# A change to a kernel

A Trainium2 kernel in raw Bass. Each change is traced through the code before it is run; then its result is given, and at the end why.

## The inputs

From the reference program:

~~~python
kernel_name = 'mk_audio_tower_d1_tok_audfeat256_r4_e6fe4e'
~~~

The reference program's inputs, by name, type and shape:

~~~text
x: float32 [8, 4, 256]
L0_tok_W1: float32 [64, 4]
L0_tok_b1: float32 [64]
L0_tok_W2: float32 [64, 64]
L0_tok_b2: float32 [64]
L0_tok_W3: float32 [64, 4]
L0_tok_b3: float32 [64]
L0_tok_W4: float32 [64, 64]
L0_tok_b4: float32 [64]
L0_attn_Wq: float32 [64, 64]
L0_attn_Wk: float32 [64, 64]
L0_attn_Wv: float32 [64, 64]
L0_attn_w_mlp: float32 [32]
L0_attn_b_mlp: float32 [1]
L0_ffn_Wg: float32 [64, 8]
L0_ffn_bg: float32 [8]
L0_ffn_W1: float32 [8, 64, 256]
L0_ffn_b1: float32 [8, 256]
L0_ffn_W2: float32 [8, 256, 64]
L0_ffn_b2: float32 [8, 64]
~~~

## The kernel

This version passes the check below. Parts that the changes do not touch are left out, as marked.

~~~python
from contextlib import ExitStack
from concourse import mybir
ALU = mybir.AluOpType
ACT = mybir.ActivationFunctionType
F32 = mybir.dt.float32
BF16 = mybir.dt.bfloat16
U32 = mybir.dt.uint32
B, DIN, L = 8, 4, 256
D, E, H = 64, 8, 256
G, DG = 2, 32
T = 8
EPS = 1e-5
P = 128
PAIRS = B // 2
TOK = 2 * L
TT = TOK // P
BLOCKS = 4
SLOTS = 32
KEYS_FROM = 3
RING = 6
LAG = 3
KR = 7
KP = 3 * 3 * 4 + 3 * 3
KX = 64 + KP
WX = 128
GROUPS = 3
HT = H // P
EULER = 2.718281828459045
TOKEN_AT = [
    dict(
        pe_stack=(-20,), pe_step=(-19, -16, -13, -10, -10, -9, -9, -7), pe_out=(-6,), pe_xa=(-2,),
        pe_project=(-1,), act_stack=(-18,), act_step=(-16, -15, -15, -11, -11, -8, -7, -5), act_out=(-4,),
        act_qk=(0,), dve_step=(-18, -18, -18, -18, -13, -12, -10, -7), dve_stats=(-6,), dve_xa=(-2,),
        dve_v=(4,), pool_norm=(10,), pe_values=(3,), pe_keys=(3,), dve_norm=(-4,)),
    dict(
        pe_stack=(-46,), pe_step=(-42, -40, -39, -37, -37, -37, -36, -34), pe_out=(-30,), pe_xa=(-20,),
        pe_project=(-19,), act_stack=(-46,), act_step=(-43, -39, -37, -36, -36, -35, -34, -34),
        act_out=(-29,), act_qk=(-14,), dve_step=(-43, -40, -39, -39, -38, -38, -35, -34), dve_stats=(-29,),
        dve_xa=(-20,), dve_v=(-14,), pool_norm=(-18,), pool_inputs=(-49,), pe_values=(-16,), pe_keys=(3,),
        dve_norm=(-24,)),
    dict(
        pe_stack=(-61,), pe_step=(-60, -59, -57, -54, -52, -49, -49, -47), pe_out=(-43,), pe_xa=(-37,),
        pe_project=(-34,), act_stack=(-61,), act_step=(-58, -57, -56, -52, -49, -47, -46, -45),
        act_out=(-42,), act_qk=(-32,), dve_step=(-60, -59, -56, -54, -52, -49, -47, -45), dve_stats=(-41,),
        dve_xa=(-37,), dve_v=(-34,), pool_norm=(-46,), pe_values=(-34,), pe_keys=(0,), dve_norm=(-38,)),
    dict(
        pe_stack=(-78,), pe_step=(-73, -70, -66, -61, -59, -58, -56, -55), act_stack=(-73,),
        act_step=(-72, -71, -65, -62, -60, -59, -57, -56),
        dve_step=(-72, -70, -66, -61, -60, -59, -56, -55), pe_out=(-52,), act_out=(-53,), dve_stats=(-52,),
        pool_norm=(-73,), pe_xa=(-47,), dve_xa=(-48,), pe_project=(-46,), act_qk=(-44,), pe_values=(-44,),
        dve_v=(-44,), pe_keys=(0,), dve_norm=(-49,))]
FREED = {3: 2}
WARM_UP, WARM_STACK, WARM_STEP = 8, 3, 1
KEEP_AT = [(19, 24, 30, 34), (14, 21, 34, 36), (16, 21, 31, 35), (14, 17, 28, 34)]
ACT_TILES = [
    (1, 2, 3, 7, 1, 1, 4, 6, 2, 2, 4, 7, 2, 3, 4, 7, 1, 4, 5, 4, 7, 2, 2, 7, 5, 2, 1, 3, 7, 5, 4, 2),
    (1, 7, 1, 3, 3, 5, 4, 5, 7, 3, 1, 1, 7, 7, 1, 5, 4, 3, 7, 4, 7, 1, 1, 3, 6, 3, 1, 3, 4, 1, 2, 2),
    (1, 7, 1, 7, 5, 1, 2, 3, 1, 2, 1, 5, 5, 3, 7, 7, 4, 3, 6, 3, 5, 4, 2, 4, 1, 3, 3, 4, 2, 1, 7, 1),
    (1, 1, 7, 3, 1, 1, 1, 6, 6, 7, 5, 2, 1, 7, 4, 5, 6, 1, 4, 1, 1, 3, 5, 4, 3, 1, 2, 2, 1, 3, 6, 5)]
UNIT_AT = [
    dict(
        pe_probs=(37, 38, 40, 41), pe_attend=(42,), pe_att_t=(46,), pe_xf=(51,), pe_gate=(54,),
        pe_gates_t=(60,), pe_up=(54, 57, 59, 61, 63, 65, 67, 68), pe_down=(61, 66, 67, 76), pe_fold=(80,),
        act_exp=(35, 36, 36, 36),
        act_gelu=(54, 55, 56, 56, 58, 58, 60, 61, 65, 65, 67, 67, 68, 68, 74, 74), act_wt=(59,),
        dve_neg=(34,), dve_pt=(36, 37, 39, 41), act_weigh=(42,), dve_resid=(45,), dve_xf=(50,),
        dve_top=(56,), dve_gates=(56,), dve_prod=(65, 67, 70, 78), dve_out=(80,), pool_norm=(41,),
        pool_exp=(45,), pool_sum=(59, 61, 68, 72), dve_norm=(49,)),
    dict(
        pe_probs=(36, 37, 40, 42), pe_attend=(44,), pe_att_t=(46,), pe_xf=(50,), pe_gate=(52,),
        pe_gates_t=(55,), pe_up=(52, 54, 56, 58, 60, 63, 65, 67), pe_down=(57, 64, 68, 71), pe_fold=(78,),
        act_exp=(36, 36, 38, 38),
        act_gelu=(52, 52, 53, 53, 56, 57, 59, 59, 60, 61, 63, 66, 67, 67, 68, 68), act_wt=(56,),
        dve_neg=(36,), dve_pt=(38, 39, 41, 42), act_weigh=(46,), dve_resid=(47,), dve_xf=(49,),
        dve_top=(51,), dve_gates=(52,), dve_prod=(62, 66, 69, 73), dve_out=(78,), pool_norm=(54,),
        pool_exp=(54,), pool_sum=(60, 60, 60, 68), dve_norm=(48,)),
    dict(
        pe_probs=(37, 38, 39, 42), pe_attend=(43,), pe_att_t=(44,), pe_xf=(51,), pe_gate=(52,),
        pe_gates_t=(53,), pe_up=(52, 53, 55, 59, 61, 62, 63, 64), pe_down=(54, 62, 63, 69), pe_fold=(71,),
        act_exp=(37, 38, 39, 40),
        act_gelu=(53, 53, 54, 54, 58, 58, 59, 59, 59, 59, 60, 60, 63, 63, 64, 64), act_wt=(56,),
        dve_neg=(35,), dve_pt=(37, 38, 40, 42), act_weigh=(44,), dve_resid=(45,), dve_xf=(49,),
        dve_top=(50,), dve_gates=(50,), dve_prod=(59, 61, 64, 72), dve_out=(83,), pool_norm=(36,),
        pool_exp=(38,), pool_sum=(43, 55, 55, 57), dve_norm=(48,)),
    dict(
        pe_probs=(20, 23), pe_attend=(29,), pe_att_t=(30,), pe_xf=(32,), pe_gate=(33,), pe_gates_t=(37,),
        pe_up=(34, 36, 37, 39, 41, 43, 44, 45), pe_down=(38, 43, 44, 47), pe_fold=(52,), act_exp=(20, 20),
# ... lines 88 to 99 left out
    def __init__(self, pair, halves, at, misc, xf_bank, fold_bank):
        self.pair, self.halves, self.at = pair, halves, at
        self.blocks = range(2 * halves[0], 2 * halves[-1] + 2)
        self.tiles = [2 * b + h for b in range(2) for h in halves]
        self.tok = P * len(self.tiles)
        self.gate_cols = slice(2 * P * halves[0], 2 * P * halves[-1] + 2 * P)
        self.queries = slice(P * halves[0], P * halves[-1] + P)
        self.misc, self.xf_bank, self.fold_bank = misc, xf_bank, fold_bank
UNITS = [Unit(p, (0, 1), UNIT_AT[p], 7, 6, 2 if p == PAIRS - 2 else 6) for p in range(PAIRS - 1)]
UNITS += [Unit(PAIRS - 1, (0,), UNIT_AT[3], 2, 3, 2), Unit(PAIRS - 1, (1,), UNIT_AT[4], 7, 3, None)]
FIRST = min(SLOTS * p + slot for p, at in enumerate(TOKEN_AT) for slots in at.values() for slot in slots)
LAST = SLOTS * (PAIRS - 1) + max(slot for slots in UNIT_AT[-1].values() for slot in slots) + 1
def due(n, pair, at, step):
    return [i for i, slot in enumerate(at.get(step, ())) if SLOTS * pair + slot == n]
def build(nc, xw, sel_d, tokw, ident_d, fold_d, iota_d, wa_d, wf_d, wd_d, b1_d, b2_d, bg_d, bm_d,
          wsc_d, gates_dram, out_d):
    with ExitStack() as ctx:
        def sb(name, shape, dt=F32):
            return ctx.enter_context(nc.sbuf_tensor(name, shape, dt))
        def sem(name):
            return ctx.enter_context(nc.semaphore(name))
# ... lines 121 to 134 left out
        bg = sb("bg", [P, E])
        bm = sb("bm", [P, 1])
        neg_bm = sb("neg_bm", [P, 1])
        wsc = sb("wsc", [P, 8, 32])
        ones32 = sb("ones32", [P, 32])
        neg_half = sb("neg_half", [P, TT])
        euler = sb("euler", [P, TT])
        zeros = sb("zeros", [P, TOK], BF16)
        xs = sb("xs", [KX, 3, TOK], BF16)
        state = sb("state", [P, 3, 2, L + 1])
# ... lines 145 to 181 left out
        bank = [ctx.enter_context(nc.psum_tensor(f"bank{i}", [P, 512], F32)) for i in range(8)]
        SCORE, KEYB, UPB, DOWNB = (0, 1), 3, (4, 5), 6
        def tokb(p):
            return ((2, 3), (4, 5), (6, 7), (4, 5))[p]
        def values_bank(p):
            return SCORE[1] if p == 0 else tokb(p)[1]
        def tok_psum(p, r, t):
            return bank[SCORE[r] if p == 0 and t % 2 else tokb(p)[r]][:, 0:L]
        def stack_psum(p, b):
            return bank[SCORE[0] if p == 0 and b == 1 else tokb(p)[0]][0:KX, L * b:L * (b + 1)]
        def up_psum(k, i):
            banks = UPB + SCORE if k == len(UNITS) - 1 else UPB
            return bank[banks[i % len(banks)]][:, 0:UNITS[k].tok]
        def tiles(ap, u):
            if len(u.halves) == 2:
                return ap
            if len(ap.shape) == 2:
                return ap.rearrange("p (b h) -> p b h", h=2)[:, :, u.halves[0]]
            return ap.rearrange("p (b h) n -> p b h n", h=2)[:, :, u.halves[0], :]
        def tokens(ap, u):
            v = ap.rearrange("p (b t) -> p b t", b=2)
            return v[:, :, u.queries]
        def folded(k, i):
            if k == len(UNITS) - 1:
                return bank[(3, 2)[i]][:, 0:P]
            return bank[UNITS[k].fold_bank][:, P * i:P * (i + 1)]
        def product(k, ep):
            c = L * (ep // 2) if k == len(UNITS) - 1 else 0
            return prod[:, ep % 2, c:c + UNITS[k].tok]
        def packed(ap):
            return ap.rearrange("p (b t) -> p b t", b=2)
        ld_x = sem("ld_x"); ld_sel = sem("ld_sel"); ld_tok = sem("ld_tok")
        ld_wa = sem("ld_wa"); ld_att = sem("ld_att")
        ld_ffn = sem("ld_ffn")
        consts_set = sem("consts_set"); zeros_set = sem("zeros_set"); corner_set = sem("corner_set")
# ... lines 217 to 242 left out
        def chain(eng, step):
            count = [0]
            def link(ins):
                count[0] += 1
                ins.then_inc(step, 1)
                eng.wait_ge(step, count[0])
            return link
        @block.sync
        def _(sp):
            def store(k):
                sp.wait_ge(out_ready, k + 1)
                u = UNITS[k]
                sp.dma_start(tiles(out_d[u.pair], u), tiles(o_sb[:], u)).then_inc(out_stored, 16)
# ... lines 256 to 259 left out
            for dst, src in ((wa_sb[:], wa_d), (ident[:], ident_d)):
                sp.dma_start(dst, src).then_inc(ld_wa, 16)
            for dst, src in ((wsc[:], wsc_d), (bm[:], bm_d.partition_broadcast(P))):
                sp.dma_start(dst, src).then_inc(ld_att, 16)
            for dst, src in ((wf_sb[:], wf_d), (wd[:], wd_d), (b1[:], b1_d), (b2[:], b2_d),
                             (bg[:], bg_d.partition_broadcast(P)), (fold[:], fold_d),
# ... lines 266 to 282 left out
        def _(pool):
            link = chain(pool, pool_step)
            vec = nc.gpsimd
            vec.memset(neg_half[:], -0.5)
# ... lines 287 to 291 left out
            def inv_std(k, u=UNITS[0]):
                inv = tiles(rstd[:, k], u)
                return vec.tensor_tensor(inv, inv, neg_half[:, 0:len(u.tiles)], ALU.pow)
            def norm1(p):
                pool.wait_ge(h1_stats, p + 1)
                inv_std(0).then_inc(rstd1_ready, 1)
            def norm2(k):
                pool.wait_ge(h2_stats, k + 1)
                inv_std(1, UNITS[k]).then_inc(rstd2_ready, 1)
            def gate_exp(k):
                u = UNITS[k]
                pool.wait_ge(gap_ready, k + 1)
                vec.tensor_tensor(tiles(egap[:], u), euler[:, 0:len(u.tiles)], tiles(gap[:], u),
                                  ALU.pow).then_inc(egap_ready, 1)
            def expert_sum(k, ep):
                n, t = 4 * k + ep, UNITS[k].tok
                pool.wait_ge(prod_ready, n + 1)
                if ep == 0:
                    if k >= 1:
                        pool.wait_ge(fold_mm, k)
                    vec.tensor_copy(acc[:, 0:t], product(k, ep)).then_inc(acc_ready, 1)
                else:
                    pool.wait_ge(acc_ready, n)
                    vec.tensor_tensor(acc[:, 0:t], acc[:, 0:t], product(k, ep),
                                      ALU.add).then_inc(acc_ready, 1)
            def input_pieces():
                x, hi, mid, lo = x_sb[:, 1:], x_pc[:, 0, 1:], x_pc[:, 1, 1:], x_pc[:, 2, 1:]
                link(vec.tensor_copy(hi, x))
                link(vec.tensor_tensor(x, x, hi, ALU.subtract))
                link(vec.tensor_copy(mid, x))
                vec.tensor_tensor(lo, x, mid, ALU.subtract).then_inc(xpc_ready, 1)
            pool.wait_ge(ld_tok, 32)
            for n in range(FIRST, LAST):
                for p in range(PAIRS):
                    for _ in due(n, p, TOKEN_AT[p], "pool_norm"):
                        norm1(p)
                    for _ in due(n, p, TOKEN_AT[p], "pool_inputs"):
                        input_pieces()
                for k, u in enumerate(UNITS):
# ... lines 331 to 337 left out
        def _(act):
            def stack_inputs(p):
                for b in range(2):
                    act.wait_ge(xs_mm, 2 * p + (b + 1 if p == 0 else 2))
                    nc.scalar.copy(xs[:, p % 3, L * b:L * (b + 1)], stack_psum(p, b)).then_inc(xs_ready, 1)
            def tok_step(p, t):
                act.wait_ge(tok_mm[p % 3][0], T * (p // 3) + t + 1)
                src = tok_psum(p, 0, t)
                if t < T - 1:
                    nc.scalar.activation(state[:, p % 3, 0, 1:L + 1], src, ACT.Relu).then_inc(tok_relu[p % 3][0], 1)
                else:
                    nc.scalar.activation(last[0:64, p % 3, 0, 1:L], src[0:64, 0:L - 1],
                                         ACT.Relu).then_inc(tok_relu[p % 3][0], 1)
                    nc.scalar.activation(last[64:128, p % 3, 0, L - 2::-1], src[64:128, 0:L - 1],
                                         ACT.Relu).then_inc(tok_relu[p % 3][0], 1)
            def token_out(p):
                act.wait_ge(h1_mm, p + 1)
                nc.scalar.activation(h1[:, p].rearrange("p t d -> p (t d)"), bank[tokb(p)[0]][:, 0:TT * D],
                                     ACT.Relu).then_inc(h1_ready, 1)
            def keep_qk(p):
                act.wait_ge(qk_mm, p + 1)
                src = bank[tokb(p)[0]]
                nc.scalar.copy(q_sb[:, p, :], src[:, 0:L]).then_inc(qk_ready, 1)
                nc.scalar.mul(nk_sb[:, p, :], src[:, L:2 * L], -1.0).then_inc(qk_ready, 1)
            def relu_tiles(n):
# ... lines 363 to 375 left out
                ins.then_inc(relu_act, 1)
            def exps(k, blk):
                if blk == UNITS[k].blocks[0]:
                    act.wait_ge(nmx_ready, k + 1)
                for qi in range(2):
                    c = 2 * blk + qi
                    ins = nc.scalar.activation(sc_sb[:, c, :], sc_sb[:, c, :], ACT.Exp, bias=nmx[:, c:c + 1])
                ins.then_inc(exp_ready, 1)
            def keep_att(k):
                u = UNITS[k]
                act.wait_ge(pv_mm, k + 1)
                if u.pair >= 1:
                    act.wait_ge(att_t, u.pair)
                nc.scalar.copy(att[:, :, u.queries],
                               bank[u.misc][:].rearrange("p (a q) -> p a q", a=2)[:, :, 0:P * len(u.halves)]
                               ).then_inc(att_ready, 1)
            def gelu(k, i):
                n, t = 16 * k + i, UNITS[k].tok
                if n == 0:
                    act.wait_ge(ld_ffn, 16 * 7)
                act.wait_ge(up_mm, n + 1)
                if n >= 8:
                    act.wait_ge(down_mm, (n - 8) // 4 + 1)
                ep, r = i // 4, i % 4
                col = (2 * ep + r % 2) * HT + r // 2
                nc.scalar.activation(hid[:, n % 8, 0:t], up_psum(k, i), ACT.Gelu,
                                     bias=b1[:, col:col + 1]).then_inc(gelu_ready, 1)
            def keep_wt(k):
                u = UNITS[k]
                t = u.tok
                act.wait_ge(wt_mm, k + 1)
                if k == len(UNITS) - 1:
                    for half, src in enumerate((u.misc, u.xf_bank)):
                        nc.scalar.copy(wbc[:, u.pair % 2, 2 * half:2 * half + 2, u.gate_cols],
                                       bank[src][:].rearrange("p (e t) -> p e t", e=2)).then_inc(wbc_copied, 1)
                    return
                if k >= 1:
                    act.wait_ge(gates_out, 16 * k)
                nc.scalar.copy(wt_sb[:, 0:t], bank[u.misc][0:E, 0:t]).then_inc(wt_ready, 1)
# ... lines 415 to 419 left out
            for n in range(FIRST, LAST):
# ... lines 421 to 429 left out
                for p in range(PAIRS):
                    for _ in due(n, p, TOKEN_AT[p], "act_stack"):
                        stack_inputs(p)
                    for t in due(n, p, TOKEN_AT[p], "act_step"):
                        tok_step(p, t)
                    for _ in due(n, p, TOKEN_AT[p], "act_out"):
                        token_out(p)
                    for _ in due(n, p, TOKEN_AT[p], "act_qk"):
                        keep_qk(p)
                if 0 <= n < SLOTS * PAIRS:
# ... lines 440 to 443 left out
        def _(dve):
            link = chain(dve, dve_step)
            vec = nc.vector
            def tok_step(p, t):
                dve.wait_ge(tok_mm[p % 3][1], T * (p // 3) + t + 1)
                src = tok_psum(p, 1, t)
                if t < T - 1:
                    vec.tensor_scalar(state[:, p % 3, 1, 1:L + 1], src, 0.0, None,
                                      ALU.max).then_inc(tok_relu[p % 3][1], 1)
                else:
                    vec.tensor_scalar(last[0:64, p % 3, 1, 1:L], src[0:64, 0:L - 1], 0.0, None,
                                      ALU.max).then_inc(tok_relu[p % 3][1], 1)
                    vec.tensor_scalar(last[64:128, p % 3, 1, L - 2::-1], src[64:128, 0:L - 1], 0.0, None,
                                      ALU.max).then_inc(tok_relu[p % 3][1], 1)
            def token_stats(src, k, u=UNITS[0]):
                for i in u.tiles:
                    ins = vec.bn_stats(stats[:, k, i, :], src[:, i, :])
                link(ins)
                for i in u.tiles:
                    ins = vec.bn_aggr(mv[:, k, i, :], stats[:, k, i, :])
                link(ins)
                return vec.tensor_scalar(tiles(rstd[:, k], u), tiles(mv[:, k], u)[:, :, 1], EPS, None, ALU.add)
            def stats1(p):
                dve.wait_ge(h1_ready, p + 1)
                if p >= 1:
                    dve.wait_ge(xn1_ready, p)
                token_stats(h1[:, p], 0).then_inc(h1_stats, 1)
            def norm1(p):
                dve.wait_ge(rstd1_ready, p + 1)
                if p >= 1:
                    dve.wait_ge(xa_mm, p)
                for i in range(TT):
                    ins = vec.tensor_scalar(xn1[:, i % 2, i // 2, :], h1[:, p, i, :], mv[:, 0, i, 0:1],
                                            rstd[:, 0, i:i + 1], ALU.subtract, ALU.mult)
                ins.then_inc(xn1_ready, 1)
            def keep_xa(p):
                dve.wait_ge(xa_mm, p + 1)
                vec.tensor_copy(xa[:, p], bank[tokb(p)[1]][:, 0:L]).then_inc(xa_ready, 1)
            def keep_v(p):
                dve.wait_ge(v_mm, p + 1)
                vec.tensor_copy(v_sb[:, p].rearrange("p t g d -> p (t g d)"),
                                bank[values_bank(p)][:, 0:TT * D]).then_inc(v_ready, 1)
            def relu_tiles(n):
                p, g = n // SLOTS, n % SLOTS
                if n >= RING:
                    dve.wait_ge(score_mm, n - RING + 1)
                for m in range(8 - ACT_TILES[p][g]):
                    j, qi = m // 2, m % 2
                    q = (g // 8) * 64 + qi * 32 + j * 8 + g % 8
                    ins = vec.tensor_scalar(relu_ring[:, n % RING, j, qi, :], nk_sb[:, p, :],
                                            q_sb[:, p, q:q + 1], 0.0, ALU.add, ALU.max)
                ins.then_inc(relu_dve, 1)
            def keep_scores(p, blk):
                dve.wait_ge(score_mm, SLOTS * p + 8 * (blk + 1))
                if p >= 1:
                    dve.wait_ge(pt_mm, 4 * (p - 1) + blk + 1)
                    dve.wait_ge(nmx_ready, p)
                for qi in range(2):
                    c = 2 * blk + qi
                    ins = vec.tensor_scalar(sc_sb[:, c, :],
                                            bank[SCORE[blk % 2]][:, qi * L:(qi + 1) * L],
                                            neg_bm[:, 0:1], None, ALU.max, ALU.max,
                                            accum_out=mx[:, c:c + 1])
                ins.then_inc(score_kept, 1)
            def neg_max(k):
                u = UNITS[k]
                dve.wait_ge(score_kept, 4 * u.pair + u.blocks[-1] + 1)
                if u.pair >= 1:
                    dve.wait_ge(exp_ready, 4 * u.pair)
                c = slice(2 * u.blocks[0], 2 * u.blocks[-1] + 2)
                vec.tensor_scalar(nmx[:, c], mx[:, c], -1.0, None, ALU.mult).then_inc(nmx_ready, 1)
            def keep_pt(k, blk):
                u = UNITS[k]
                dve.wait_ge(pt_mm, 4 * u.pair + blk + 1)
                if u.pair >= 1 and blk == 0:
                    dve.wait_ge(pv_mm, u.pair)
                for kh in range(2):
                    ins = vec.tensor_copy(
                        pt[:, kh, :, blk].rearrange("p b q j -> p b (q j)"),
                        bank[u.misc][:, 256 * kh:256 * kh + 256].rearrange("p (t b) -> p b t", b=4))
                ins.then_inc(pt_ready, 1)
            def residual1(k):
                u = UNITS[k]
                dve.wait_ge(att_t, k + 1)
                if u.pair >= 2:
                    dve.wait_ge(out_ready, u.pair - 1)
                n = P * len(u.halves)
                weights, halves = rec[:, u.halves[0]:u.halves[-1] + 1], attn[:, u.halves[0]:u.halves[-1] + 1]
                sums = bank[u.misc][:, L:L + n].rearrange("p (r d) -> p r d", d=DG)[:, :, 0]
                link(vec.reciprocal(weights.rearrange("p h r -> p (h r)"), sums))
                link(vec.tensor_tensor(halves.rearrange("p h r d -> p (h r) d"),
                                       bank[u.misc][:, 0:n].rearrange("p (r d) -> p r d", d=DG),
                                       weights.rearrange("p h r -> p (h r)")[:, :, None].broadcast_to([P, n // DG, DG]),
                                       ALU.mult))
                for half in u.halves:
                    src = attn[:, half].rearrange("p (b g) d -> p b g d", g=G)
# ... lines 540 to 547 left out
            def norm2(k):
                u = UNITS[k]
                dve.wait_ge(rstd2_ready, k + 1)
                if u.pair >= 1:
                    dve.wait_ge(xf_mm, u.pair)
                for i in u.tiles:
                    ins = vec.tensor_scalar(xn2[:, i], h2[:, u.pair % 2, i:i + 1, :].broadcast_to([P, 2, D]),
                                            mv[:, 1, i, 0:1], rstd[:, 1, i:i + 1], ALU.subtract, ALU.mult)
                ins.then_inc(xn2_ready, 1)
            def keep_xf(k):
                u = UNITS[k]
                dve.wait_ge(xf_mm, k + 1)
                if u.pair >= 2:
                    dve.wait_ge(up_mm, 16 * (u.pair - 1))
                vec.tensor_copy(tokens(xf[:, u.pair % 2, :], u),
                                packed(bank[u.xf_bank][:, 0:u.tok])).then_inc(xf_ready, 1)
            def top2(k):
# ... lines 565 to 569 left out
                vec.tensor_tensor(tiles(lg[:], u), bank[u.misc][:, 0:nt * E].rearrange("p (t e) -> p t e", e=E),
                                  bg[:, None, :].broadcast_to([P, nt, E]), ALU.add).then_inc(lg_ready, 1)
                dve.wait_ge(lg_ready, k + 1)
                for i in u.tiles:
                    ins = vec.max(top[:, i, :], lg[:, i, :])
                link(ins)
                vec.tensor_tensor(tiles(gap[:], u), tiles(top[:, :, 1], u), tiles(top[:, :, 0], u),
                                  ALU.subtract).then_inc(gap_ready, 1)
                for i in u.tiles:
                    ins = vec.max_index(topi[:, i, :], top[:, i, :], lg[:, i, :])
                link(ins)
                link(vec.tensor_copy(tiles(topf[:], u), tiles(topi[:, :, 0:2], u)))
                for c in range(2):
                    ins = vec.tensor_tensor(tiles(oh[:, c], u), iota8[:, None, :].broadcast_to([P, nt, E]),
                                            tiles(topf[:, :, c:c + 1], u).broadcast_to([P, nt, E]),
                                            ALU.is_equal)
                link(ins)
            def gate_weights(k):
                u = UNITS[k]
                nt = len(u.tiles)
                dve.wait_ge(egap_ready, k + 1)
                link(vec.tensor_scalar(tiles(gden[:], u), tiles(egap[:], u), 1.0, None, ALU.add))
                link(vec.reciprocal(tiles(gw[:, :, 0], u), tiles(gden[:], u)))
                link(vec.tensor_tensor(tiles(gw[:, :, 1], u), tiles(gw[:, :, 0], u), tiles(egap[:], u),
                                       ALU.mult))
                for c in range(2):
                    w = tiles(oh[:, c], u)
                    ins = vec.tensor_tensor(w, w, tiles(gw[:, :, c:c + 1], u).broadcast_to([P, nt, E]),
                                            ALU.mult)
                link(ins)
                vec.tensor_tensor(tiles(wdense[:], u), tiles(oh[:, 0], u), tiles(oh[:, 1], u),
                                  ALU.add).then_inc(w_ready, 1)
            def weigh_expert(k, ep):
                u = UNITS[k]
                n = 4 * k + ep
                dve.wait_ge(down_mm, n + 1)
                if k == len(UNITS) - 1:
                    dve.wait_ge(wbc_copied, ep // 2 + 1)
                    dve.wait_ge(acc_ready, 4 * k)
                else:
                    dve.wait_ge(wbc_ready, 16 * 2 * (k + 1))
                    if n >= 2:
                        dve.wait_ge(acc_ready, n - 1)
                vec.scalar_tensor_tensor(product(k, ep), bank[DOWNB][:, 0:u.tok],
                                         b2[:, ep:ep + 1], wbc[:, u.pair % 2, ep, u.gate_cols],
                                         ALU.add, ALU.mult).then_inc(prod_ready, 1)
            def residual2(k):
                u = UNITS[k]
                dve.wait_ge(fold_mm, k + 1)
                if u.pair >= 1:
                    dve.wait_ge(out_stored, 16 * u.pair)
                if k == len(UNITS) - 1:
                    for i, t in enumerate(u.tiles):
                        ins = vec.tensor_tensor(o_sb[:, t], folded(k, i)[:, 0:D], h2[:, u.pair % 2, t], ALU.add)
                    ins.then_inc(out_ready, 1)
                    return
                vec.tensor_tensor(tiles(o_sb[:], u),
                                  bank[u.fold_bank][:, 0:u.tok].rearrange("p (t c) -> p t c", c=P)[:, :, 0:D],
                                  tiles(h2[:, u.pair % 2], u), ALU.add).then_inc(out_ready, 1)
            vec.memset(ws[64:KX, D:2 * D], 0.0).then_inc(corner_set, 1)
            vec.memset(zeros[:], 0.0).then_inc(zeros_set, 1)
            dve.wait_ge(ld_x, 16)
            link(vec.tensor_copy(x_pc[:, 0, 0], x_sb[:, 0]))
            link(vec.tensor_tensor(x_sb[:, 0], x_sb[:, 0], x_pc[:, 0, 0], ALU.subtract))
            link(vec.tensor_copy(x_pc[:, 1, 0], x_sb[:, 0]))
            vec.tensor_tensor(x_pc[:, 2, 0], x_sb[:, 0], x_pc[:, 1, 0],
                              ALU.subtract).then_inc(xpc0_ready, 1)
            dve.wait_ge(ld_att, 32)
            link(vec.tensor_scalar(neg_bm[:], bm[:], -1.0, None, ALU.mult))
            dve.wait_ge(consts_set, 1)
            for n in range(FIRST, LAST):
                for p in range(PAIRS):
                    for blk in due(n, p, {"keep": KEEP_AT[p]}, "keep"):
                        keep_scores(p, blk)
                for k, u in enumerate(UNITS):
                    for _ in due(n, u.pair, u.at, "dve_neg"):
                        neg_max(k)
                    for i in due(n, u.pair, u.at, "dve_pt"):
                        keep_pt(k, u.blocks[i])
                    for _ in due(n, u.pair, u.at, "dve_resid"):
                        residual1(k)
                    for _ in due(n, u.pair, u.at, "dve_norm"):
                        norm2(k)
                    for _ in due(n, u.pair, u.at, "dve_xf"):
                        keep_xf(k)
                    for _ in due(n, u.pair, u.at, "dve_top"):
                        top2(k)
                    for _ in due(n, u.pair, u.at, "dve_gates"):
                        gate_weights(k)
                    for i in due(n, u.pair, u.at, "dve_prod"):
                        weigh_expert(k, i)
                    for _ in due(n, u.pair, u.at, "dve_out"):
                        residual2(k)
                for p in range(PAIRS):
                    for t in due(n, p, TOKEN_AT[p], "dve_step"):
                        tok_step(p, t)
                    for _ in due(n, p, TOKEN_AT[p], "dve_stats"):
                        stats1(p)
                    for _ in due(n, p, TOKEN_AT[p], "dve_norm"):
                        norm1(p)
                    for _ in due(n, p, TOKEN_AT[p], "dve_xa"):
                        keep_xa(p)
                    for _ in due(n, p, TOKEN_AT[p], "dve_v"):
                        keep_v(p)
                if 0 <= n < SLOTS * PAIRS:
# ... lines 675 to 678 left out
        def _(pe):
            mm = nc.tensor.matmul
            def mm_columns(dst, lhs, rhs, start, stop):
                for c in range(0, lhs.shape[-1], 32):
                    ins = mm(dst[c:c + 32], lhs[:, c:c + 32], rhs, start=start, stop=stop)
                return ins
            def keep_warm(n, dst=bank[DOWNB][:]):
                for _ in range(n):
                    mm(dst, zeros[:, 0:P], zeros[:, 0:dst.shape[-1]], start=True, stop=True)
            def stack_inputs(p):
                if p == 0:
                    pe.wait_ge(xpc0_ready, 1)
                else:
                    pe.wait_ge(xpc_ready, 1)
                    if p in FREED:
                        pe.wait_ge(qk_ready, 2 * FREED[p])
                        pe.wait_ge(v_ready, FREED[p])
                for b in range(2):
                    if p >= 1 and b == 1:
                        pe.wait_ge(xs_mm, 2 * p + 1)
                    c = 1 + 2 * p + b
                    rows = slice(32 * (c % 3), 32 * (c % 3) + KR)
                    for i in range(3):
                        ins = mm(stack_psum(p, b), sel[rows, i, :], x_pc[rows, i, c // 3, :],
                                 start=(i == 0), stop=(i == 2))
                    ins.then_inc(xs_mm, 1)
                if p == 0:
                    keep_warm(WARM_STACK)
            def inputs_term(p, t, start):
                ins = []
                for c in range(2):
                    for r in range(2):
                        b, back = (r, c) if t % 2 else (c, r)
                        x = xs[64 * r:64 * r + KP, p % 3, L * b:L * (b + 1)]
                        ins.append(mm(tok_psum(p, r, t)[64 * c:64 * c + 64], ws[64 * r:64 * r + KP, 0:D],
                                      x[:, ::-1] if back else x, start=start, stop=not start or t == 0))
                return ins[2:]
            def state_term(p, t, c, start):
                return [mm(tok_psum(p, r, t)[64 * c:64 * c + 64], tokw_sb[64 * r:64 * r + 64, 0:D],
                           state[64 * r:64 * r + 64, p % 3, c, 0:L], start=start, stop=not start) for r in range(2)]
            def tok_step(p, t):
                mine = tok_mm[p % 3]
                if t == 0:
                    if p == 0:
                        pe.wait_ge(ws_ready, 1)
                    pe.wait_ge(xs_ready, 2 * (p + 1))
                    done = inputs_term(p, 0, True)
                    done[0].then_inc(mine[0], 1)
                    done[1].then_inc(mine[1], 1)
                    if p == 0:
                        keep_warm(WARM_STEP)
                        inputs_term(p, 1, True)
                        pe.wait_ge(ld_tok, 32)
                        pe.wait_ge(consts_set, 1)
                    return
                if p > 0:
                    pe.wait_ge(tok_relu[p % 3][1], (T + 1) * (p // 3) + t)
                for c in range(2):
                    if p == 0 or c == 0:
                        pe.wait_ge(tok_relu[p % 3][c], (T + 1) * (p // 3) + t)
                    done = state_term(p, t, c, p > 0)
                if p > 0:
                    done = inputs_term(p, t, False)
                done[0].then_inc(mine[0], 1)
                done[1].then_inc(mine[1], 1)
                if p == 0 and t < T - 1:
                    keep_warm(1, tok_psum(p, 0, t + 1))
                    inputs_term(p, t + 1, True)
            def token_out(p):
                if p == 0:
                    pe.wait_ge(ws_ready, 2)
                    pe.wait_ge(corner_set, 1)
                for b in range(2):
                    pe.wait_ge(tok_relu[p % 3][b], (T + 1) * (p // 3 + 1))
                for b in range(2):
                    for h in range(2):
                        i = 2 * b + h
                        dst = bank[tokb(p)[0]][:, D * i:D * (i + 1)]
                        mm_columns(dst, last[:, p % 3, b, P * h:P * (h + 1)], tokw_sb[:, D:2 * D], start=True, stop=False)
                        ins = mm_columns(dst, xs[:, p % 3, b * L + P * h:b * L + P * (h + 1)], ws[:, D:2 * D],
                                         start=False, stop=True)
                ins.then_inc(h1_mm, 1)
            def transpose_xn1(p):
                if p == 0:
                    pe.wait_ge(ld_wa, 32)
                pe.wait_ge(xn1_ready, p + 1)
                for h in range(2):
                    ins = nc.tensor.transpose(bank[tokb(p)[1]][:, P * h:P * (h + 1)],
                                              xn1[:, h].rearrange("p b d -> p (b d)"), ident[:])
                ins.then_inc(xa_mm, 1)
            def project(p):
                if p == 0:
                    pe.wait_ge(ld_att, 32)
                pe.wait_ge(xa_ready, p + 1)
                for c in range(2):
                    ins = mm_columns(bank[tokb(p)[0]][:, L * c:L * (c + 1)], wa_sb[:, c, :], xa[:, p, :],
                             start=True, stop=True)
                ins.then_inc(qk_mm, 1)
            def project_values(p):
                for h in range(2):
                    ins = mm_columns(bank[values_bank(p)][:, P * h:P * (h + 1)], xa[:, p, P * h:P * (h + 1)],
                             wa_sb[:, 2, :], start=True, stop=True)
                ins.then_inc(v_mm, 1)
            def project_keys(p):
                if p == 0:
                    pe.wait_ge(xa_ready, 1)
                else:
                    pe.wait_ge(relu_act, SLOTS * p)
                mm_columns(bank[KEYB][:, 0:L], wa_sb[:, 1, :], xa[:, p, :], start=True, stop=True).then_inc(keys_mm, 1)
            def scores(n):
                p, g = n // SLOTS, n % SLOTS
                blk, s = g // 8, g % 8
                if n == 8:
                    pe.wait_ge(v_ready, 1)
                if s == 0 and 4 * p + blk >= 2:
                    pe.wait_ge(score_kept, 4 * p + blk - 1)
                pe.wait_ge(relu_dve, n + 1)
                pe.wait_ge(relu_act, n + 1)
                for j in range(4):
                    ins = mm(bank[SCORE[blk % 2]][32 * j:32 * j + 32, :], wsc[:, s, :],
                             relu_ring[:, n % RING, j].rearrange("p q k -> p (q k)"),
                             start=(s == 0), stop=(s == 7))
                ins.then_inc(score_mm, 1)
            def transpose_probs(k, blk):
                u = UNITS[k]
                pe.wait_ge(exp_ready, 4 * u.pair + blk + 1)
                if blk != u.blocks[0]:
                    pe.wait_ge(pt_ready, 4 * u.pair + blk)
                elif k == 0:
                    pe.wait_ge(v_ready, 3)
                elif u.pair < PAIRS - 1:
                    pe.wait_ge(wt_ready, k)
                elif k == len(UNITS) - 2:
                    pe.wait_ge(v_ready, PAIRS)
                    pe.wait_ge(qk_ready, 2 * PAIRS)
                elif k == len(UNITS) - 1:
                    pe.wait_ge(wt_ready, k - 1)
                for kh in range(2):
                    for qi in range(2):
                        ins = nc.tensor.transpose(
                            bank[u.misc][:, P * (2 * kh + qi):P * (2 * kh + qi + 1)],
                            sc_sb[:, 2 * blk + qi, P * kh:P * (kh + 1)], ident[:])
                ins.then_inc(pt_mm, 1)
            def attend(k):
                u = UNITS[k]
                n = P * len(u.halves)
                pe.wait_ge(pt_ready, 4 * u.pair + u.blocks[-1] + 1)
                pe.wait_ge(v_ready, u.pair + 1)
                for part in range(2):
                    for kh in range(2):
                        for r in range(4):
                            lhs = v_sb[:, u.pair, 2 * kh + r // 2, r % 2, :] if part == 0 else ones32[:]
                            ins = mm(bank[u.misc][32 * r:32 * r + 32, L * part:L * part + n], lhs,
                                     pt[:, kh, r, u.blocks[0]:u.blocks[-1] + 1].rearrange("p b q j -> p (b q j)"),
                                     start=(kh == 0), stop=(kh == 1))
                ins.then_inc(pv_mm, 1)
            def transpose_att(k):
                u = UNITS[k]
                pe.wait_ge(att_ready, k + 1)
                for a in range(2):
                    for i, half in enumerate(u.halves):
                        ins = nc.tensor.transpose(bank[u.misc][:, L * a + P * i:L * a + P * (i + 1)],
                                                  att[:, a, P * half:P * (half + 1)], ident[:])
                ins.then_inc(att_t, 1)
# ... lines 843 to 858 left out
            def gate(k):
                u = UNITS[k]
                if k == 0:
                    pe.wait_ge(ld_ffn, 16 * 7)
                    pe.wait_ge(qk_ready, 2 * PAIRS)
                    pe.wait_ge(v_ready, PAIRS)
                pe.wait_ge(xf_ready, k + 1)
                pe.wait_ge(h2_ready, k + 1)
                for i, t in enumerate(u.tiles):
                    ins = mm_columns(bank[u.misc][:, E * i:E * (i + 1)], xf[:, u.pair % 2, P * t:P * (t + 1)],
                             wf_sb[:, E * H // 2:], start=True, stop=True)
                ins.then_inc(gate_mm, 1)
            def transpose_gates(k):
                u = UNITS[k]
                pe.wait_ge(w_ready, k + 1)
                if k == len(UNITS) - 1:
                    for ep in range(E // 2):
                        dst = bank[(u.misc, u.xf_bank)[ep // 2]]
                        for i, t in enumerate(u.tiles):
                            c = L * (ep % 2) + P * i
                            for e2 in range(2):
                                ins = mm(dst[64 * e2:64 * e2 + 64, c:c + P],
                                         wdense[:, t, 2 * ep + e2:2 * ep + e2 + 1].broadcast_to([P, D]),
                                         ident[:], start=True, stop=True)
# ... lines 883 to 887 left out
            def up_two(k, i):
                u = UNITS[k]
                last_unit = k == len(UNITS) - 1
                for e2 in range(2):
# ... lines 892 to 901 left out
                    rows = slice(64 * e2, 64 * e2 + 64)
                    mm(packed(up_psum(k, i + e2)), wf_sb[rows, P * (i // 2):P * (i // 2 + 1)],
                       tokens(xf[rows, u.pair % 2, :], u), start=True, stop=True).then_inc(up_mm, 1)
            def down(k, ep):
# ... lines 906 to 908 left out
                if n >= 1:
                    pe.wait_ge(prod_ready, n)
                if ep == 0 and k >= 1 and UNITS[k - 1].fold_bank == DOWNB:
                    pe.wait_ge(out_ready, k)
                for ht in range(HT):
# ... lines 914 to 935 left out
                if not last_unit or ep == 3:
                    ins.then_inc(fold_mm, 1)
            pe.wait_ge(zeros_set, 1)
            keep_warm(WARM_UP)
            pe.wait_ge(sel_ready, 1)
            pe.wait_ge(xpc0_ready, 1)
            for j in range(3):
                ins = mm(bank[tokb(0)[1]][0:KX, 0:WX], sel[0:KR, 3 + j, :], x_pc[0:KR, j, 0, 0:WX],
                         start=(j == 0), stop=(j == 2))
            ins.then_inc(ws_mm, 1)
            for n in range(FIRST, LAST):
                for k, u in enumerate(UNITS):
                    for i in due(n, u.pair, u.at, "pe_probs"):
                        transpose_probs(k, u.blocks[i])
                    for _ in due(n, u.pair, u.at, "pe_attend"):
                        attend(k)
                    for _ in due(n, u.pair, u.at, "pe_att_t"):
                        transpose_att(k)
                    for _ in due(n, u.pair, u.at, "pe_xf"):
                        transpose_xn2(k)
                    for _ in due(n, u.pair, u.at, "pe_gate"):
                        gate(k)
                    for i in due(n, u.pair, u.at, "pe_up"):
                        up_two(k, 2 * i)
                    for i in due(n, u.pair, u.at, "pe_down"):
                        down(k, i)
                    for _ in due(n, u.pair, u.at, "pe_gates_t"):
                        transpose_gates(k)
                    for i in due(n, u.pair, u.at, "pe_fold"):
                        fold_experts(k, i)
                for p in range(PAIRS):
                    for _ in due(n, p, TOKEN_AT[p], "pe_stack"):
                        stack_inputs(p)
                    for t in due(n, p, TOKEN_AT[p], "pe_step"):
                        tok_step(p, t)
                    for _ in due(n, p, TOKEN_AT[p], "pe_out"):
                        token_out(p)
                    for _ in due(n, p, TOKEN_AT[p], "pe_xa"):
                        transpose_xn1(p)
                    for _ in due(n, p, TOKEN_AT[p], "pe_project"):
                        project(p)
                    for _ in due(n, p, TOKEN_AT[p], "pe_values"):
                        project_values(p)
                    for _ in due(n, p, TOKEN_AT[p], "pe_keys"):
                        project_keys(p)
                if 0 <= n - LAG < SLOTS * PAIRS:
                    scores(n - LAG)
def kernel(x, L0_tok_W1, L0_tok_b1, L0_tok_W2, L0_tok_b2, L0_tok_W3, L0_tok_b3, L0_tok_W4, L0_tok_b4,
           L0_attn_Wq, L0_attn_Wk, L0_attn_Wv, L0_attn_w_mlp, L0_attn_b_mlp, L0_ffn_Wg, L0_ffn_bg,
           L0_ffn_W1, L0_ffn_b1, L0_ffn_W2, L0_ffn_b2):
    import numpy as np
    import concourse.bacc as bacc
    from concourse.bass_utils import run_bass_kernel_spmd
    f = lambda a: np.asarray(a)
    x, W1, W2, W3, W4 = f(x), f(L0_tok_W1), f(L0_tok_W2), f(L0_tok_W3), f(L0_tok_W4)
    arrays = {}
    w = np.zeros((KR, WX), np.float32)
    w[0:4, 0:D] = W1.T
    w[4, 0:D] = f(L0_tok_b1)
    w[5, 0:D] = f(L0_tok_b2)
    w[0:4, D:2 * D] = W3.T
    w[4, D:2 * D] = f(L0_tok_b3)
    w[5:7, D:2 * D] = f(L0_tok_b4)
    xw = np.zeros((GROUPS, 32, 3, L), np.float32)
    xw[0, 0:KR, 0, 0:WX] = w
    for b in range(B):
        c = 1 + b
        xw[c % 3, 0:4, c // 3] = x[b]
        xw[c % 3, 4:KR, c // 3] = 1
    arrays["xw"] = xw.reshape(32 * GROUPS, 3, L)
    sel = np.zeros((GROUPS, 32, 6, KX), np.float32)
    for at in (0, 64):
        for j in range(3):
# ... lines 1009 to 1015 left out
    arrays["sel"] = sel.reshape(32 * GROUPS, -1)
    tokw = np.zeros((P, 2 * D), np.float32)
    for r in (0, 64):
        tokw[r:r + 64, 0:D] = W2.T
# ... lines 1020 to 1022 left out
    arrays["fold"] = np.tile(np.eye(D, dtype=np.float32), (2, 2))
    arrays["iota"] = np.tile(np.arange(E, dtype=np.float32), (P, 1))
    wv = f(L0_attn_Wv).reshape(DG, G, D).transpose(1, 0, 2).reshape(D, D)
    wa = np.zeros((P, 3, P), np.float32)
    for at in (0, 64):
        for c, w in enumerate((f(L0_attn_Wq), f(L0_attn_Wk), wv)):
            wa[at:at + 64, c, at:at + 64] = w.T
    arrays["wa"] = wa
    wf = np.zeros((P, E * H // 2 + E), np.float32)
    w1 = f(L0_ffn_W1).reshape(E // 2, 2, D, H)
    for e2 in range(2):
# ... lines 1034 to 1039 left out
    arrays["bg"] = f(L0_ffn_bg)
    arrays["bm"] = f(L0_attn_b_mlp)
    wsc = np.zeros((P, 8, 32), np.float32)
    for r in range(4):
        for s in range(8):
            wsc[32 * r:32 * r + 32, s, 4 * s + r] = f(L0_attn_w_mlp)
    arrays["wsc"] = wsc
    nc = bacc.Bacc("TRN2", target_bir_lowering=False, num_devices=1)
    arrays = {f"in_{k}": np.ascontiguousarray(a) for k, a in arrays.items()}
    args = [nc.dram_tensor(k, a.shape, mybir.dt.from_np(a.dtype), kind="ExternalInput").ap()
            for k, a in arrays.items()]
    out = nc.dram_tensor("out", (PAIRS, P, TT, D), F32, kind="ExternalOutput").ap()
    gates = nc.dram_tensor("gates", (len(UNITS), E, TOK), F32, kind="Internal").ap()
# ... lines 1053 to 1057 left out
~~~

## The check

Each version is built for the chip and then run in the instruction-level simulator with its race detector on. The run must end, and the outputs must be finite and agree with the reference within bounds. A version can fail by a data race, a semaphore race, a deadlock, NaN or inf, wrong values, a read of memory that it has not written, or a refusal by the build. The simulator fills memory that was never written with NaN and refuses most reads of bytes that still belong to an earlier tile.

## Change 1, to the kernel above

~~~diff
--- before.py
+++ after.py
@@ -50,7 +50,7 @@
         pool_norm=(-73,), pe_xa=(-47,), dve_xa=(-48,), pe_project=(-46,), act_qk=(-44,), pe_values=(-44,),
         dve_v=(-44,), pe_keys=(0,), dve_norm=(-49,))]
 FREED = {3: 2}
-WARM_UP, WARM_STACK, WARM_STEP = 8, 3, 1
+WARM_UP, WARM_STACK, WARM_STEP, WARM_SLOTS = 8, 3, 1, 24
 KEEP_AT = [(19, 24, 30, 34), (14, 21, 34, 36), (16, 21, 31, 35), (14, 17, 28, 34)]
 ACT_TILES = [
     (1, 2, 3, 7, 1, 1, 4, 6, 2, 2, 4, 7, 2, 3, 4, 7, 1, 4, 5, 4, 7, 2, 2, 7, 5, 2, 1, 3, 7, 5, 4, 2),
@@ -494,6 +494,9 @@
                                             q_sb[:, p, q:q + 1], 0.0, ALU.add, ALU.max)
                 ins.then_inc(relu_dve, 1)
             def keep_scores(p, blk):
+                if p == 0 and blk == 0:
+                    dve.wait_ge(ld_att, 32)
+                    link(vec.tensor_scalar(neg_bm[:], bm[:], -1.0, None, ALU.mult))
                 dve.wait_ge(score_mm, SLOTS * p + 8 * (blk + 1))
                 if p >= 1:
                     dve.wait_ge(pt_mm, 4 * (p - 1) + blk + 1)
@@ -634,8 +637,6 @@
             link(vec.tensor_copy(x_pc[:, 1, 0], x_sb[:, 0]))
             vec.tensor_tensor(x_pc[:, 2, 0], x_sb[:, 0], x_pc[:, 1, 0],
                               ALU.subtract).then_inc(xpc0_ready, 1)
-            dve.wait_ge(ld_att, 32)
-            link(vec.tensor_scalar(neg_bm[:], bm[:], -1.0, None, ALU.mult))
             dve.wait_ge(consts_set, 1)
             for n in range(FIRST, LAST):
                 for p in range(PAIRS):
@@ -716,7 +717,7 @@
             def state_term(p, t, c, start):
                 return [mm(tok_psum(p, r, t)[64 * c:64 * c + 64], tokw_sb[64 * r:64 * r + 64, 0:D],
                            state[64 * r:64 * r + 64, p % 3, c, 0:L], start=start, stop=not start) for r in range(2)]
-            def tok_step(p, t):
+            def tok_step(n, p, t):
                 mine = tok_mm[p % 3]
                 if t == 0:
                     if p == 0:
@@ -741,6 +742,8 @@
                     done = inputs_term(p, t, False)
                 done[0].then_inc(mine[0], 1)
                 done[1].then_inc(mine[1], 1)
+                if TOKEN_AT[0]["pe_out"][0] < n < 0:
+                    keep_warm(1, bank[SCORE[0]][:, 0:L])
                 if p == 0 and t < T - 1:
                     keep_warm(1, tok_psum(p, 0, t + 1))
                     inputs_term(p, t + 1, True)
@@ -799,6 +802,10 @@
                              relu_ring[:, n % RING, j].rearrange("p q k -> p (q k)"),
                              start=(s == 0), stop=(s == 7))
                 ins.then_inc(score_mm, 1)
+                if n < WARM_SLOTS and s < 7:
+                    for j in range(4):
+                        mm(bank[SCORE[blk % 2]][32 * j:32 * j + 32, :], zeros[:, 0:32], zeros[:],
+                           start=False, stop=False)
             def transpose_probs(k, blk):
                 u = UNITS[k]
                 pe.wait_ge(exp_ready, 4 * u.pair + blk + 1)
@@ -967,7 +974,7 @@
                     for _ in due(n, p, TOKEN_AT[p], "pe_stack"):
                         stack_inputs(p)
                     for t in due(n, p, TOKEN_AT[p], "pe_step"):
-                        tok_step(p, t)
+                        tok_step(n, p, t)
                     for _ in due(n, p, TOKEN_AT[p], "pe_out"):
                         token_out(p)
                     for _ in due(n, p, TOKEN_AT[p], "pe_xa"):
~~~

### Trace

**Step 1. Hunks in order.**
- Constants: a fourth name, `WARM_SLOTS`, equal to 24.
- `keep_scores`: for p=0, blk=0 a wait on `ld_att` and the `neg_bm` computation through `link` (semaphore `dve_step`).
- DVE prologue: the same wait and computation are removed.
- `tok_step` on PE takes `n`. For -6 < n < 0 it adds a matmul of `zeros` into `bank[SCORE[0]][:, 0:L]` (bank 0, 256 columns).
- `scores`: for n < 24 and s < 7, four added matmuls of `zeros` into the score bank, with start and stop false.
- The call site passes `n`.

**Step 2. Names and shapes.**
The constants line unpacks four values into four names. `TOKEN_AT[0]["pe_out"][0]` is -6. The PE loop calls `tok_step(n, p, t)`, and the ACT and DVE functions called `tok_step` are separate closures that keep two arguments.
`zeros` is [128, 512] bf16. `keep_warm` takes `zeros[:, 0:P]` and `zeros[:, 0:256]` into a [128, 256] fp32 PSUM slice. The score filler takes 32 stationary columns and 512 moving columns into [32, 512], exactly one bank, within the limit of 512 output columns. Output partitions start at 0, 32, 64 and 96. These operands are legal for TensorE.

**Step 3. Who writes `zeros`?**
DVE executes `vec.memset(zeros[:], 0.0).then_inc(zeros_set, 1)`, and PE executes `pe.wait_ge(zeros_set, 1)` before its first matmul. All 512 columns are set, so none of the new reads can meet NaN.

**Step 4. Which token steps get the filler?**
Pair 1 has `pe_step` (-42, -40, -39, -37, -37, -37, -36, -34). Adding 32 gives -10, -8, -7, -5, -5, -5, -4, -2, so t=3 through t=7 qualify at n = -5, -5, -5, -4, -2. Pair 0's last step is at -7, outside the window. Pair 2 starts at 64-60 = 4, and pair 3 at 96-73 = 23. Five fillers are emitted. The t=0 early return is not involved.

**Step 5. Does ACT still read bank 0 when a filler writes it?**
For pair 0, `tok_psum` puts odd t at r=0 into bank 0. The last such step is t=7, read twice by ACT into `last`. ACT's slot for that is -5, so slot numbers alone would allow a collision with the PE filler at -5.
However, PE runs `token_out(0)` at n=-6, before any new filler. It does `pe.wait_ge(tok_relu[p % 3][b], (T + 1) * (p // 3 + 1))`, which is 9 for both b. ACT gives `tok_relu[0][0]` seven increments for t=0..6 and two for t=7, the ninth coming from its second read of bank 0. Pair 3 shares this semaphore, but its ACT steps come after on the same queue. PE therefore cannot pass -6 until the reads are complete, and the collision suspicion is closed by that wait.

**Step 6. Other bank 0 users before scores.**
`stack_psum(0, 1)` lies in bank 0, columns 256:512. ACT's copy increments `xs_ready`, and pair 0's first step waits for `2 * (p + 1)` = 2, so that read is long over. `values_bank(0)` is bank 1. Pair 0's `token_out` and projections use banks 2 and 3. Pair 1 works in banks 4 and 5, so the filler's `start=True` clears no open group there: the PSUM page of the Trainium skill limits the clearing to the bank and quadrants written.
Pair 0's row-tiled writes into bank 0 finished before the filler, since ACT consumed them. The first score write follows at n=3 with `start=(s == 0)` over all 512 columns, which replaces whatever the filler left.

**Step 7. Score fillers, trips n=0, 6, 7.**
At n=0, s=0 the real four matmuls start the groups for all four quadrants of bank 0. The fillers then write the same partitions and columns with start false, so the has-written bits are set and zero is added. At n=6 the same happens. At n=7, s=7 the real matmul has `stop=True`, and no filler follows. The sum equals the old sum.
The filler's bf16 operands join a group whose other weights are fp32. Each filler matmul has both operands from one bf16 buffer and accumulates in fp32. The pair 1 token groups likewise combine fp32 `state` with bf16 `xs`, and each instruction carries its own operand types.

**Step 8. Does a filler run after its reader is released?**
`keep_scores(0, 0)` waits for `score_mm` of 8, incremented by the last real matmul of n=7. Fillers of n=0..6 precede it, and the TensorE page says matmuls start and complete in program order. At n=8 fillers go to bank 1, following `pe.wait_ge(v_ready, 1)`, which covers DVE's value read from bank 1. At n=16 PE waits `score_kept` of 4*0+2-1 = 1 before its real s=0 matmul, and the fillers for bank 0 come after it. At n=23, s=7: none. At n=24 `n < WARM_SLOTS` is false. So block 3 has no filler, and its accumulation is unchanged.
Fillers follow the `score_mm` increment and read no `relu_ring`, so ring reuse by ACT and DVE stays safe.

**Step 9. `neg_bm` at its new place.**
The printed readers of `neg_bm` are the `tensor_scalar` calls in `keep_scores`. `KEEP_AT[0][0]` is 19, and later keeps are at 24, 30 and 34 and in later pairs, so p=0, blk=0 is first on DVE. There the sequence is `ld_att` of 32, then the multiply, then `link`, which waits on the new count before the read. `ld_att` receives two increments of 16, so 32 means both loads landed.
`link` counts at emission, and the block emits in program order. The moved call takes a later count and the others shift down consistently; DVE alone is the printed user of that chain.

**Step 10. What went with the removed wait and link?**
On DVE `ld_att` covers `wsc` and `bm`; only `bm` is read there in the printed lines. The removed link also separated the last `x_pc` write from the loop. DVE does not read `x_pc` later; PE takes it through `xpc0_ready`. Pool's `input_pieces` touches `x_sb[:, 1:]`, disjoint from DVE's `x_sb[:, 0]`. The wait on `consts_set` remains.
Could the later wait hang? `project(0)` on PE already needs `ld_att` of 32 before q and k exist, and the SP sends those two loads without anything from the moved lines. No cycle arises.

**Step 11. Left-out lines.**
`down`, `fold_experts`, parts of `top2` and `residual1` and the SP's rest are partly left out. No printed line ties them to bank 0 before slot 3 or to `neg_bm`.

**Step 12. Weighing.**
No fault was established. The riskiest new access is the bank 0 filler at n=-5 against ACT's t=7 read, closed by `token_out(0)` waiting for nine on both `tok_relu` semaphores. Next is the zero accumulation into open score groups, closed by s=7 carrying no filler. The forecast is a run that ends with unchanged values.

Verdict before the run: it passes the check (chance of passing: 91 in 100).

### Result

The version passed the check.

## Why change 1 passed

A near version failed with a data race:

~~~text
PsumBankConflict: PSUM bank conflict (core 0): Activation READ(bank4) and the earlier PE WRITE(bank4) both use PSUM bank 4, partitions 0-31, and nothing orders them: the earlier instruction is PE instruction #102 and engine Activation is only synchronized with PE instructions through #100.
Prior Instruction I-2685 :  PE Matmult out=[dt.float32@bank4_set:[[512, 128], [1, 256]]] in=[dt.bfloat16@zeros_set:[[512, 128], [1, 256]], dt.bfloat16@zeros_set:[[512, 128], [1, 128]]] start_tensor_calc=True stop_tensor_calc=True tile_size=(128, 128) tile_position=(0, 0) 
[cut]
~~~

From that version to this one:

~~~diff
--- before.py
+++ after.py
@@ -51,5 +51,5 @@
         dve_v=(-44,), pe_keys=(0,), dve_norm=(-49,))]
 FREED = {3: 2}
-WARM_UP, WARM_STACK, WARM_STEP, WARM_PAIRS, WARM_SLOTS = 8, 3, 1, 2, 24
+WARM_UP, WARM_STACK, WARM_STEP, WARM_SLOTS = 8, 3, 1, 24
 KEEP_AT = [(19, 24, 30, 34), (14, 21, 34, 36), (16, 21, 31, 35), (14, 17, 28, 34)]
 ACT_TILES = [
@@ -718,5 +718,5 @@
                 return [mm(tok_psum(p, r, t)[64 * c:64 * c + 64], tokw_sb[64 * r:64 * r + 64, 0:D],
                            state[64 * r:64 * r + 64, p % 3, c, 0:L], start=start, stop=not start) for r in range(2)]
-            def tok_step(p, t):
+            def tok_step(n, p, t):
                 mine = tok_mm[p % 3]
                 if t == 0:
@@ -743,7 +743,8 @@
                 done[0].then_inc(mine[0], 1)
                 done[1].then_inc(mine[1], 1)
-                if p <= WARM_PAIRS and t < T - 1:
+                if TOKEN_AT[0]["pe_out"][0] < n < 0:
+                    keep_warm(1, bank[SCORE[0]][:, 0:L])
+                if p == 0 and t < T - 1:
                     keep_warm(1, tok_psum(p, 0, t + 1))
-                if p == 0 and t < T - 1:
                     inputs_term(p, t + 1, True)
             def token_out(p):
@@ -974,5 +975,5 @@
                         stack_inputs(p)
                     for t in due(n, p, TOKEN_AT[p], "pe_step"):
-                        tok_step(p, t)
+                        tok_step(n, p, t)
                     for _ in due(n, p, TOKEN_AT[p], "pe_out"):
                         token_out(p)
~~~

The tightest place is the new write into bank 0. ACT's pair 0, t=7 step reads bank 0 and is scheduled at slot -5, the slot of the first fillers. `if TOKEN_AT[0]["pe_out"][0] < n < 0:` admits fillers only after `token_out(0)` at slot -6, where `pe.wait_ge(tok_relu[p % 3][b], (T + 1) * (p // 3 + 1))` demands 9. ACT makes seven increments for t=0..6 and two at t=7, so both last reads are done.

The near version wrote `tok_psum(p, 0, t + 1)` for every `p <= WARM_PAIRS`. For pair 1 that is bank 4 at every t, so the filler, issued after `done[0].then_inc(mine[0], 1)`, hits the bank that increment has just released to ACT. The message shows this: `zeros` into `bank4`, PE #102, ACT synchronized through #100. #100 is likely `done[0]`; the message does not name the step. `p == 0` protected the old filler, because pair 0 alternates banks with t.

The rule, from the message and the PSUM page: two engines on one bank and quadrant need an order, whatever the values.

In `scores`, fillers stop at s=6, ahead of the increment `keep_scores` needs.

On a chip. No chip run of this version is shown, and a pass in the simulator leaves that open.

The trace in hindsight. Step 5 decided it: nine increments on `tok_relu` before any new bank 0 filler. Step 4's five fillers recount correctly: slots -5, -5, -5, -4, -2. Steps 7 and 8 close the score fillers: the s=7 matmul is last, and `score_kept` of 1 guards the reuse of bank 0 at n=16. Step 9 puts the `neg_bm` write and its link before the first printed reader.

Step 11 leaves unprinted lines open. The pass settles, for the simulator only, the doubts about mixed operand types in one accumulation group and about the moved `ld_att` wait.

To carry over. When a filler matmul is added after an increment that releases a PSUM bank, check for each pair and step which bank it writes, and find a PE wait that covers that bank's last reader before the filler issues.
